# A change to a kernel

A Trainium2 kernel in raw Bass. Each change is traced through the code before it is run; then its result is given, and at the end why.

## The inputs

From the reference program:

~~~python
kernel_name = 'mk_lm_tower_d1_tok_ids1024_r4_ac8eb6'
~~~

The reference program's inputs, by name, type and shape:

~~~text
x: int32 [2, 2048]
L0_tok_emb: float32 [8000, 256]
L0_tok_wq: float32 [256, 256]
L0_tok_bq: float32 [256]
L0_tok_wk: float32 [256, 256]
L0_tok_bk: float32 [256]
L0_tok_wv: float32 [256, 256]
L0_tok_bv: float32 [256]
L0_tok_wo: float32 [256, 256]
L0_tok_bo: float32 [256]
L0_attn_f_in_w: float32 [1024, 256]
L0_attn_f_conv_w: float32 [512, 4]
L0_attn_f_conv_b: float32 [512]
L0_attn_f_xproj_w: float32 [48, 512]
L0_attn_f_dt_w: float32 [512, 16]
L0_attn_f_dt_b: float32 [512]
L0_attn_f_A_log: float32 [512, 16]
L0_attn_f_D: float32 [512]
L0_attn_f_out_w: float32 [256, 512]
L0_attn_b_in_w: float32 [1024, 256]
L0_attn_b_conv_w: float32 [512, 4]
L0_attn_b_conv_b: float32 [512]
L0_attn_b_xproj_w: float32 [48, 512]
L0_attn_b_dt_w: float32 [512, 16]
L0_attn_b_dt_b: float32 [512]
L0_attn_b_A_log: float32 [512, 16]
L0_attn_b_D: float32 [512]
L0_attn_b_out_w: float32 [256, 512]
L0_ffn_U1: float32 [256, 64]
L0_ffn_V1: float32 [64, 1024]
L0_ffn_b1: float32 [1024]
L0_ffn_U2: float32 [1024, 64]
L0_ffn_V2: float32 [64, 256]
L0_ffn_b2: float32 [256]
~~~

## The kernel

This version passes the check below. Parts that the changes do not touch are left out, as marked.

~~~python
import concourse.bass as bass
from concourse import mybir
from contextlib import ExitStack, contextmanager
import numpy as np
FP32 = mybir.dt.float32
BF16 = mybir.dt.bfloat16
I32 = mybir.dt.int32
U32 = mybir.dt.uint32
ALU = mybir.AluOpType
ACT = mybir.ActivationFunctionType
AX = mybir.AxisListType
P = 128
B, S, D = 2, 2048, 256
# ... lines 14 to 18 left out
PARTS = 3
# ... lines 20 to 23 left out
CH = 512
NC = S // CH
NT = S // P
KD = D // P
VW = 32
LN_EPS = 1e-5
DI, DS, DC, R = 512, 16, 4, 16
ND = DI // P
X_DT, X_B, X_C = 0, 32, 64
XPW = X_C + DS
# ... lines 34 to 37 left out
def semaphores(nc):
    taken = []
    def sem(name, start=ONE):
        taken.append(nc.alloc_semaphore(name=name))
# ... lines 42 to 47 left out
def identity(pool, tile, cleared, done):
    pool.memset(tile, 0.0).then_inc(cleared, 1)
    pool.wait_ge(cleared, ONE + 1)
    pool.affine_select(out=tile, in_=tile, compare_op=ALU.not_equal, fill=1.0, base=0,
                       pattern=[[-1, tile.shape[1]]], channel_multiplier=1).then_inc(done, 1)
def embed_and_project(nc, sem, x, emb, weights, biases, q_scr, k_scr, v_all):
    with ExitStack() as ctx:
# ... lines 55 to 71 left out
        parts = [sb(f"p_parts{n}", [P, 2, PARTS, KD, CH], BF16) for n in "qk"]
# ... lines 73 to 94 left out
        with nc.Block() as block:
            @block.sync
            def _(sp):
# ... lines 98 to 104 left out
                for b, c, n, buf in chunks(sp):
                    for a, scr in enumerate((q_scr, k_scr)):
                        sp.wait_ge(parts_ok[a], ONE + n + 1)
                        for i in range(PARTS):
                            dst = scr[i, bass.ds(b, 1), :, bass.ds(c * CH, CH)].rearrange("b (k p) s -> p (b k) s", p=P)
                            sp.dma_start(dst, parts[a][:, buf, i]).then_inc(stored[a][buf], 16)
# ... lines 111 to 172 left out
            def _(dve):
# ... lines 174 to 184 left out
                for b, c, n, buf in chunks(dve):
                    for a in range(2):
                        dve.wait_ge(full_ok[a], ONE + KD * n + KD)
                        dve.wait_ge(stored[a][buf], ONE + (n - buf) * 8 * PARTS)
                        part = [parts[a][:, buf, i] for i in range(PARTS)]
                        done = (n * 2 + a) * 3
                        nc.vector.tensor_copy(part[0], full[a][:, :, :]).then_inc(step, 1)
                        dve.wait_ge(step, ONE + done + 1)
                        nc.vector.tensor_tensor(rest[:, :, :], full[a][:, :, :], part[0], ALU.subtract).then_inc(step, 1)
                        dve.wait_ge(step, ONE + done + 2)
                        nc.vector.tensor_copy(part[1], rest[:, :, :]).then_inc(step, 1)
                        dve.wait_ge(step, ONE + done + 3)
                        nc.vector.tensor_tensor(part[2], rest[:, :, :], part[1], ALU.subtract).then_inc(parts_ok[a], 1)
                        dve.wait_ge(parts_ok[a], ONE + n + 1)
                    dve.wait_ge(v_mm, ONE + n + 1)
                    for g in range(H // HG):
                        cols = slice(g * HG * DK, (g + 1) * HG * DK)
# ... lines 202 to 206 left out
def weight_transposes(nc, sem, sb, ident, banks, dirs, win_scr, xp_scr, dtw_scr, ow_scr):
    win = sb("w_in", [P, 2, 2 * DI // P, D], FP32)
    xp = sb("w_xp", [R + 2 * DS, 2, DI], FP32)
    dtw = sb("w_dt", [P, 2, ND, R], FP32)
    ow = sb("w_out", [P, 2, KD, DI], FP32)
    win_t = sb("w_in_t", [P, 2, KD, 2 * DI], FP32)
    xp_t = sb("w_xp_t", [P, 2, ND, XPW], FP32)
    dtw_t = sb("w_dt_t", [R, 2, DI], FP32)
# ... lines 215 to 218 left out
    for z in range(2):
        for m in range(2 * DI // P):
            for k in range(KD):
                blocks.append((win[:, z, m, k * P:(k + 1) * P], P, P,
                               [(win_t[:, z, k, m * P:(m + 1) * P], 0, P)]))
        for k in range(ND):
            cols = slice(k * P, (k + 1) * P)
# ... lines 226 to 231 left out
    def load(eng):
        for z, w in enumerate(dirs):
            eng.dma_start(win[:, z], w["in_w"].rearrange("(m p) k -> p m k", p=P)).then_inc(loaded, 16)
# ... lines 235 to 262 left out
def attention(nc, sem, q_scr, k_scr, v_all, o_scr, weights):
    with ExitStack() as ctx:
# ... lines 265 to 308 left out
        def bank(i):
# ... lines 310 to 323 left out
        with nc.Block() as block:
            @block.sync
            def _(sp):
                def load(g, buf, heads=range(HG), parts=range(len(Q_PART))):
                    for h in heads:
                        for stack, scr, part in ((k_st, k_scr, K_PART), (q_st, q_scr, Q_PART)):
                            src = scr.rearrange("a b (g h d) s -> a (b g) h d s", h=HG, d=DK)
                            for i in parts:
                                a = part[i]
# ... lines 333 to 413 left out
            def _(pe):
                def max_blocks(m, buf, c, first, end, loads=None):
                    for i in range(first, end):
# ... lines 417 to 428 left out
                        nc.tensor.matmul(bank(i), q_st[0:KQ, buf, bass.ds(c, 1), h, st * P:(st + 1) * P].rearrange("p c n -> p (c n)"),
# ... lines 430 to 489 left out
                def body(g, buf, first, last):
                    pe.wait_ge(v_staged, ONE + g + 1)
                    pe.nop(nofuse=True)
                    chunk(g, buf, 0, None if first else 1 - buf, buf, AHEAD, True)
# ... lines 494 to 506 left out
            def _(act):
# ... lines 508 to 515 left out
                def chunk(g, c, first, with_neg):
                    e = g * NC + c
                    for t in range(NT):
                        if t >= 1 or not first:
# ... lines 520 to 526 left out
                        if t == 0 and not first:
# ... lines 528 to 534 left out
                def body(g, buf, first, last):
                    chunk(g, 0, first, True)
# ... lines 537 to 544 left out
            def _(dve):
                def maxima(m):
                    for i in range(BLK):
# ... lines 548 to 550 left out
                        nc.vector.reduce_max(mx[:, i // NC, i % NC:i % NC + 1], bank(i), AX.X).then_inc(m_maxed, 1)
# ... lines 552 to 560 left out
def normalize(nc, dve, h, stats, mv, std, rstd, xn, sems, n):
    step, mv_ok, std_ok, xn_ok = sems
    for t in range(4):
        last = nc.vector.bn_stats(stats[:, t], h[:, t])
# ... lines 565 to 568 left out
        last = nc.vector.bn_aggr(mv[:, t], stats[:, t])
# ... lines 570 to 573 left out
    for t in range(4):
        last = nc.vector.tensor_scalar(xn[:, t], h[:, t], mv[:, t, 0:1], rstd[:, t:t + 1], ALU.subtract, ALU.mult)
# ... lines 576 to 592 left out
def attention_out(nc, sem, o_scr, inv_scr, wo, bo, h_scr, xn_scr):
    with ExitStack() as ctx:
# ... lines 595 to 607 left out
        xn = sb("o_xn", [P, 2, 4, D], FP32)
# ... lines 609 to 622 left out
        with nc.Block() as block:
# ... lines 624 to 646 left out
            def _(pe):
                pe.wait_ge(w_in, ONE + 32)
                pe.wait_ge(ident_ok, ONE + 1)
                def transposes(n, buf):
                    pe.wait_ge(xn_ok, ONE + n + 1)
                    pe.wait_ge(t_ok, ONE + n - buf)
                    for t in range(4):
                        for k in range(KD):
                            last = nc.tensor.transpose(ps_t[:, buf, k, t * P:(t + 1) * P], xn[:, buf, t, k * P:(k + 1) * P],
# ... lines 656 to 688 left out
                    act.wait_ge(x_stored[buf], ONE + 16 * B * NC // 2)
            @block.vector
            def _(dve):
                def scale(n, buf):
                    dve.wait_ge(in_ok[buf], ONE + (n - buf) * 32 + 64)
                    dve.wait_ge(h_ps, ONE + n - buf)
                    nc.vector.tensor_tensor(o_n[:, buf], o_in[:, buf], inv[:, buf], ALU.mult).then_inc(on_ok, 1)
                def norm(n, buf):
                    dve.wait_ge(h_ps, ONE + n + 1)
                    dve.wait_ge(h_stored[buf], ONE + (n - buf) * 8)
                    nc.vector.tensor_tensor(h[:, buf], ps_h[:, buf], bias[:, None, :].to_broadcast([P, 4, D]),
                                            ALU.add).then_inc(h_ok, 1)
                    dve.wait_ge(h_ok, ONE + n + 1)
                    dve.wait_ge(t_ps, ONE + n - buf)
                    normalize(nc, dve, h[:, buf], stats, mv, std[:, :], rstd[:, :], xn[:, buf], (step, mv_ok, std_ok, xn_ok), n)
                dve.wait_ge(sums_in, ONE + 16 * NC)
                nc.vector.reciprocal(sums[:, :], sums[:, :]).then_inc(inv_ok, 1)
                dve.wait_ge(w_in, ONE + 32)
                in_steps(dve, scale, norm)
NX = 2
NA = 2
TILES = ND * DS
NTB = CH // P
NDA, NHS, NG, NBU = 5, 8, 4, 3
LAG = 4
X_DT, X_B, X_C = 0, 32, 64
XPW = X_C + DS
CQ = 2
CAP = 20.0
def mamba(nc, sem, dirs, win_scr, xp_scr, dtw_scr, xn_scr, y_scr, c_scr):
    with ExitStack() as ctx:
        def sb(name, shape, dt):
            return ctx.enter_context(nc.sbuf_tensor("m_" + name, shape, dt))
        def pb(name, shape, dt):
            return ctx.enter_context(nc.psum_tensor("m_" + name, shape, dt))
        def s_(name):
            return sem("m_" + name, 0)
        STEPS = 2 * B * NC
        LAST = STEPS * TILES
        def where(s):
            z, b, p = s // (B * NC), s // NC % B, s % NC
            return z, b, p, (NC - 1 - p if z else p)
        ident = sb("ident", [P, P], FP32)
        win = sb("win", [P, KD, 2 * DI], FP32)
        wxp = sb("wxp", [P, 2, ND, XPW], FP32)
        wdt = sb("wdt", [R, 2, DI], FP32)
        conv_w = sb("conv_w", [P, 2, ND, DC], FP32)
        cols = sb("cols", [P, 2, 3, ND], FP32)
        a_cur = sb("a_cur", [P, 2, ND, DS], FP32)
        taps = sb("taps", [P, 2, ND, DC, P], FP32)
        skips = sb("skips", [P, 2, ND, P], FP32)
        xn = sb("xn", [P, 2, KD, CH], FP32)
        xh = sb("xh", [P, ND, CH], FP32)
        halo = sb("halo", [P, ND, DC - 1], FP32)
        xc = sb("xc", [P, 2, ND, CH], FP32)
        zs = sb("zs", [P, 2, NTB, DI], FP32)
        ysb = sb("ysb", [P, ND, CH], FP32)
        proj = sb("proj", [XPW, 2, CH], FP32)
        bt = sb("bt", [P, 2, NTB, DS], FP32)
        delta = sb("delta", [P, 2, ND, CH], FP32)
        du = sb("du", [P, ND, CH], FP32)
        dut = sb("dut", [P, 2, NTB, DI], FP32)
        cb = sb("cb", [P, 2, CQ, CH], FP32)
        bu = sb("bu", [P, NBU, NTB, DI], FP32)
        da = sb("da", [P, NDA, CH], FP32)
        hs = sb("hs", [P, NHS, CH], FP32)
        g = sb("g", [P, NG, CH], FP32)
        carry = sb("carry", [P, DS, ND], FP32)
        ps_y = pb("ps_y", [P, ND, CH], FP32)
        ps_x = pb("ps_x", [P, NX, CH], FP32)
        ps_a = pb("ps_a", [P, NA, CH], FP32)
        cleared, ident_ok = sem("m_cleared"), sem("m_ident_ok")
        w_in, win_in, xn_in = s_("w_in"), s_("win_in"), [s_("xn_in0"), s_("xn_in1")]
        taps_ok, a_exp, a_ok = s_("taps_ok"), s_("a_exp"), s_("a_ok")
        filled, taken, conved = s_("filled"), s_("taken"), s_("conved")
        z_ok, x_ok, delta_ok, du_ok = s_("z_ok"), s_("x_ok"), s_("delta_ok"), s_("du_ok")
        capped, e_ok, ln_ok, halo_ok = s_("capped"), s_("e_ok"), s_("ln_ok"), s_("halo_ok")
        c_out, c_in = s_("c_out"), [s_("c_in0"), s_("c_in1")]
        bt_ok, da_ok, bu_ps, h_ok, carry_ok = s_("bt_ok"), s_("da_ok"), s_("bu_ps"), s_("h_ok"), s_("carry_ok")
        g_ok, summed, y_ok = s_("g_ok"), s_("summed"), s_("y_ok")
# ... lines 769 to 775 stand in the diff
        takes = {x: f + 1 for f, x in enumerate(by_act)}
        def evacuated(eng, f):
            u, j = order[f]
            if CONV <= j < YT:
                eng.wait_ge(conved, u * ND + j - CONV + 1)
            elif DELTA <= j < Z:
# ... lines 782 to 804 stand in the diff
            def _(sp):
# ... lines 806 to 817 stand in the diff
                def store_c(s):
                    sp.wait_ge(taken, takes[s, PROJ])
                    sp.dma_start(c_scr[s % 2], proj[X_C:X_C + DS, s % 2]).then_inc(c_out, 16)
                def load_c(s, h):
                    n = s * (DS // CQ) + h
                    if n >= 2:
                        sp.wait_ge(g_ok, (n - 1) * CQ * ND)
                    if h == 0:
                        sp.wait_ge(c_out, 16 * (s + 1))
                    sp.dma_start(cb[:, n % 2], c_scr[s % 2, h * CQ:(h + 1) * CQ].partition_broadcast(P)).then_inc(c_in[n % 2], 16)
                def store_y(s):
                    z, b, p, c = where(s)
                    sp.wait_ge(taken, takes[s + 2, YT + ND - 1])
                    sp.dma_start(y_scr[z][b, :, c * CH:(c + 1) * CH].rearrange("(k p) s -> p k s", p=P), ysb[:, :]).then_inc(stored, 16)
                load_xn(0)
                load_win(0)
                for z, w in enumerate(dirs):
                    sp.dma_start(conv_w[:, z], w["conv_w"].rearrange("(k p) c -> p k c", p=P)).then_inc(w_in, 16)
                    for i, name in enumerate(("conv_b", "dt_b", "D")):
                        sp.dma_start(cols[:, z, i], w[name].rearrange("(k p) -> p k", p=P),
                                     allow_slow_non_contiguous=True).then_inc(w_in, 16)
                    sp.dma_start(a_cur[:, z], w["A_log"].rearrange("(k p) n -> p k n", p=P)).then_inc(w_in, 16)
                    sp.dma_start(wxp[:, z], xp_scr[z]).then_inc(w_in, 16)
                    sp.dma_start(wdt[:, z], dtw_scr[z]).then_inc(w_in, 16)
                load_xn(1)
                store_c(0)
                load_c(0, 0)
                for s in range(STEPS):
                    load_c(s, 1)
                    if s + 2 < STEPS:
# ... lines 848 to 857 stand in the diff
                        load_c(s + 1, 0)
                store_y(STEPS - 1)
                sp.wait_ge(stored, 16 * STEPS)
            @block.gpsimd
            def _(pool):
                identity(nc.gpsimd, ident[:, :], cleared, ident_ok)
                def make_du(s):
                    pool.wait_ge(delta_ok, (s + 1) * ND)
                    pool.wait_ge(x_ok, s + 1)
                    if s:
                        pool.wait_ge(filled, number[s - 1, DUT + NTB - 1] + 1)
                    for dt in range(ND):
                        last = nc.gpsimd.tensor_tensor(du[:, dt], delta[:, s % 2, dt], xc[:, s % 2, dt], ALU.mult)
                    last.then_inc(du_ok, 1)
                make_du(0)
                for t in range(LAST):
                    s, k = divmod(t, TILES)
                    n = k // ND
                    quarter = s * (DS // CQ) + n // CQ
                    if k % (CQ * ND) == 0:
                        pool.wait_ge(c_in[quarter % 2], 16 * (quarter // 2 + 1))
                    if t >= NG:
                        pool.wait_ge(summed, t - NG + 1)
                    pool.wait_ge(h_ok, t + 1)
                    nc.gpsimd.tensor_tensor(g[:, t % NG], hs[:, t % NHS], cb[:, quarter % 2, n % CQ], ALU.mult).then_inc(g_ok, 1)
                    if k == DU_AT and s + 1 < STEPS:
# ... lines 884 to 905 stand in the diff
                            pe.wait_ge(y_ok, (s - 1) * ND)
                        for tb in range(NTB):
# ... lines 908 to 931 stand in the diff
                            last = nc.tensor.transpose(bank[:, tb * DS:(tb + 1) * DS], proj[X_B:X_B + DS, q, tb * P:(tb + 1) * P],
                                                       ident[X_B:X_B + DS, X_B:X_B + DS])
                    elif j < Z:
                        dt = j - DELTA
                        last = nc.tensor.matmul(bank, wdt[:, z, dt * P:(dt + 1) * P], proj[X_DT:X_DT + R, q], start=True, stop=True)
                    else:
                        tb = j - DUT
                        if tb == 0:
# ... lines 940 to 946 stand in the diff
                    pe.wait_ge(bt_ok, (s * DS + n + 1) * NTB)
                    if t >= NX:
                        pe.wait_ge(h_ok, t - NX + 1)
                    for tb in range(NTB):
                        last = nc.tensor.transpose(ps_x[:, t % NX, tb * P:(tb + 1) * P],
                                                   bu[:, (s * DS + n) % NBU, tb, i * P:(i + 1) * P], ident[:, :])
                    last.then_inc(bu_ps, 1)
                def add(t):
                    s, k = divmod(t, TILES)
                    n, i = divmod(k, ND)
                    if n == 0 and s:
                        pe.wait_ge(y_ok, (s - 1) * ND + i + 1)
                    pe.wait_ge(g_ok, t + 1)
                    for tb in range(NTB):
                        last = nc.tensor.matmul(ps_y[:, i, tb * P:(tb + 1) * P], g[:, t % NG, tb * P:(tb + 1) * P], ident[:, :],
# ... lines 962 to 987 stand in the diff
                    z, b, p, c = where(s if s < STEPS else 0)
                    q, f = s % 2, number[s, j]
                    bank = ps_a[:, f % NA]
                    if j == XH and s:
                        act.wait_ge(filled, number[s - 1, CONV + ND - 1] + 1)
                        if p:
                            act.wait_ge(taken, takes[s - 1, XH + ND - 1])
                            nc.scalar.activation(halo[:, :, :], xh[:, :, 0:DC - 1] if z else xh[:, :, CH - (DC - 1):CH], ACT.Copy
                                                 ).then_inc(halo_ok, 1)
                            act.wait_ge(halo_ok, s // NC * (NC - 1) + p)
                    act.wait_ge(filled, f + 1)
                    if j < CONV:
                        nc.scalar.activation(xh[:, j], bank, ACT.Copy).then_inc(taken, 1)
                    elif j < PROJ:
                        if j == YT and s > 2:
                            act.wait_ge(stored, 16 * (s - 2))
                        nc.scalar.activation(ysb[:, j - YT], bank, ACT.Copy).then_inc(taken, 1)
                    elif j == PROJ:
                        if s >= 2:
                            act.wait_ge(c_out, 16 * (s - 1))
                        nc.scalar.activation(proj[:, q], bank[0:XPW], ACT.Copy).then_inc(taken, 1)
                    elif j == BT:
                        nc.scalar.activation(bt[:, q].rearrange("p t n -> p (t n)"), bank[:, 0:NTB * DS], ACT.Copy).then_inc(taken, 1)
                    elif j < DUT:
                        nc.scalar.activation(zs[:, q, j - Z], bank, ACT.Copy).then_inc(taken, 1)
                    else:
                        nc.scalar.activation(dut[:, q, j - DUT], bank, ACT.Copy).then_inc(taken, 1)
                def silu_x(s):
                    act.wait_ge(conved, (s + 1) * ND)
                    nc.scalar.activation(xc[:, s % 2], xc[:, s % 2], ACT.Silu).then_inc(x_ok, 1)
                def silu_z(s):
                    act.wait_ge(taken, takes[s, Z + NTB - 1])
                    nc.scalar.activation(zs[:, s % 2], zs[:, s % 2], ACT.Silu).then_inc(z_ok, 1)
                def softplus(s, half):
                    dts = slice(half * 2, half * 2 + 2)
                    act.wait_ge(capped, s * ND + half * 2 + 2)
                    nc.scalar.activation(delta[:, s % 2, dts], delta[:, s % 2, dts], ACT.Exp).then_inc(e_ok, 1)
                    act.wait_ge(e_ok, s * 2 + half + 1)
                    nc.scalar.activation(delta[:, s % 2, dts], delta[:, s % 2, dts], ACT.Ln, bias=1.0).then_inc(ln_ok, 1)
                def stage_a(s, j):
                    if j == SILU:
                        if s < STEPS:
                            silu_x(s)
                        if s:
                            silu_z(s - 1)
                        nc.scalar.preload_act_table_set("natural_log_exp_and_others")
                    elif j >= SOFTPLUS:
                        if s < STEPS:
                            softplus(s, j - SOFTPLUS)
                    elif (s, j) in number:
                        take(s, j)
                act.wait_ge(w_in, 16 * 14)
                nc.scalar.activation(a_cur[:, :], a_cur[:, :], ACT.Exp).then_inc(a_exp, 1)
                act.wait_ge(a_exp, 1)
                nc.scalar.activation(a_cur[:, :], a_cur[:, :], ACT.Copy, scale=-1.0).then_inc(a_ok, 1)
                for k in sorted(ACT_AT):
                    stage_a(0, ACT_AT[k])
                def turn(m, tb):
                    s, n = divmod(m, DS)
                    if n == 0:
                        act.wait_ge(taken, takes[s, DUT + tb])
                    if m >= NBU:
                        act.wait_ge(bu_ps, (m - NBU + 1) * ND)
                    nc.scalar.activation(bu[:, m % NBU, tb], dut[:, s % 2, tb], ACT.Copy, scale=bt[:, s % 2, tb, n:n + 1]).then_inc(bt_ok, 1)
                act.wait_ge(a_ok, 1)
                for tb in range(NTB):
                    turn(0, tb)
                for t in range(LAST):
                    s, k = divmod(t, TILES)
                    n, i = divmod(k, ND)
                    z, q = where(s)[0], s % 2
                    if k == 0:
                        act.wait_ge(delta_ok, (s + 1) * ND)
                    if s * DS + n + 1 < STEPS * DS:
                        turn(s * DS + n + 1, i)
                    if t >= NDA:
                        act.wait_ge(h_ok, t - NDA + 1)
                    nc.scalar.activation(da[:, t % NDA], delta[:, q, i], ACT.Exp, scale=a_cur[:, z, i, n:n + 1]).then_inc(da_ok, 1)
                    if k in ACT_AT:
                        stage_a(s + 1, ACT_AT[k])
                for j in range(YT, PROJ):
                    take(STEPS + 1, j)
            @block.vector
            def _(dve):
                def take_conv(s, j):
                    z, b, p, c = where(s)
                    q, f = s % 2, number[s, j]
                    if s >= 2 and j == CONV:
                        dve.wait_ge(summed, (s - 1) * TILES)
                    dve.wait_ge(filled, f + 1)
                    nc.vector.tensor_scalar(xc[:, q, j - CONV], ps_a[:, f % NA], cols[:, z, 0, j - CONV:j - CONV + 1], None, ALU.add
                                            ).then_inc(conved, 1)
                def cap(s, dt):
                    q, f = s % 2, number[s, DELTA + dt]
                    if s >= 2 and dt == 0:
                        dve.wait_ge(du_ok, s - 1)
                    dve.wait_ge(filled, f + 1)
                    nc.vector.tensor_scalar(delta[:, q, dt], ps_a[:, f % NA], cols[:, where(s)[0], 1, dt:dt + 1], CAP, ALU.add, ALU.min
                                            ).then_inc(capped, 1)
                def join(s, dt):
                    q, f = s % 2, number[s, DELTA + dt]
                    dve.wait_ge(ln_ok, s * 2 + dt // 2 + 1)
                    nc.vector.scalar_tensor_tensor(out=delta[:, q, dt], in0=ps_a[:, f % NA], scalar=cols[:, where(s)[0], 1, dt:dt + 1],
                                                   in1=delta[:, q, dt], op0=ALU.add, op1=ALU.max).then_inc(delta_ok, 1)
                def stage_a(s, j):
                    if j >= JOIN:
                        join(s, j - JOIN)
                    elif j >= DELTA:
                        cap(s, j - DELTA)
# ... lines 1097 to 1105 left out
                for z in range(2):
                    for dt in range(ND):
                        for tap in range(DC):
                            last = nc.vector.tensor_scalar(taps[:, z, dt, tap], ident[:, :], conv_w[:, z, dt, tap:tap + 1], None, ALU.mult)
# ... lines 1110 to 1113 left out
                for k in sorted(DVE_AT):
                    stage_a(0, DVE_AT[k])
                for t in range(LAST):
# ... lines 1117 to 1119 left out
                    rev = slice(None, None, -1) if z else slice(None)
# ... lines 1121 to 1129 left out
                    if i == ND - 1 and p < NC - 1:
                        first = t % NHS - (ND - 1)
                        dve.wait_ge(h_ok, t + 1)
                        nc.vector.reduce_max(carry[:, n, :], hs[:, first:first + ND, end:end + 1], AX.X).then_inc(carry_ok, 1)
                    if s and k in range(GATE_AT, GATE_AT + ND):
                        gate(s - 1, k - GATE_AT)
                    if s + 1 < STEPS and k in DVE_AT:
                        stage_a(s + 1, DVE_AT[k])
                for i in range(ND):
                    gate(STEPS - 1, i)
def mamba_out_and_ffn(nc, sem, y_scr, ow_scr, h_scr, u1, v1, b1, u2, v2, b2, out):
    NF = FF // P
    NY = 2 * DI // P
    NCH = T // CH
    with ExitStack() as ctx:
# ... lines 1145 to 1159 left out
        xn = sb("xn", [P, 2, 4, D], FP32)
# ... lines 1161 to 1189 left out
        with nc.Block() as block:
# ... lines 1191 to 1207 left out
            def _(pe):
# ... lines 1209 to 1216 left out
                def transposes(n, buf):
                    pe.wait_ge(xn_ok, ONE + n + 1)
                    pe.wait_ge(t_ok, ONE + n)
                    for t in range(4):
                        for k in range(KD):
                            last = nc.tensor.transpose(ps_t[:, k, t * P:(t + 1) * P], xn[:, buf, t, k * P:(k + 1) * P], ident[:, :])
# ... lines 1223 to 1296 left out
            def _(dve):
                def norm(n, buf):
# ... lines 1299 to 1302 left out
                    normalize(nc, dve, h[:, buf], stats, mv, std[:, :], rstd[:, :], xn[:, buf], (step, mv_ok, std_ok, xn_ok), n)
# ... lines 1304 to 1317 left out
def lm_tower(nc, a, out):
# ... lines 1319 to 1326 left out
    y_scr = scratch("y_scr", [2, B, DI, S], FP32)
    win_scr = scratch("win_scr", [2, D, 2 * DI], FP32)
    xp_scr = scratch("xp_scr", [2, P, ND, XPW], FP32)
    dtw_scr = scratch("dtw_scr", [2, R, DI], FP32)
# ... lines 1331 to 1348 left out
def kernel(**inputs):
# ... lines 1350 to 1353 left out
    for name, value in inputs.items():
# ... lines 1355 to 1361 left out
~~~

## The check

Each version is built for the chip and then run in the instruction-level simulator with its race detector on. The run must end, and the outputs must be finite and agree with the reference within bounds. A version can fail by a data race, a semaphore race, a deadlock, NaN or inf, wrong values, a read of memory that it has not written, or a refusal by the build. The simulator fills memory that was never written with NaN and refuses most reads of bytes that still belong to an earlier tile. The race detector takes semaphore waits and drains, with what follows from them, as order. Queue order serves between TensorE's matmuls and transposes, except in the row-tile case below; on another engine it does not order a compute instruction's write after an earlier compute instruction's read, whatever the distance. It also counts as data races, when nothing orders them, two engines on one PSUM bank and 32-partition quadrant, reads included; two matmuls from different row tiles of one tiling mode into one bank and quadrant; and two Pool instructions in which different Q7 cores both read or both write the same 16 partitions, the cores being counted from each operand's start partition. A wait on an engine's compute instruction covers its earlier compute instructions. Most reads of SBUF or PSUM bytes last written under another tensor's name are refused, padding included.

## Change 1, to the kernel above

~~~diff
--- before.py
+++ after.py
@@ -769,7 +769,8 @@
         stored = s_("stored")
         XH, CONV, YT, PROJ, BT, DELTA, Z, DUT = 0, 4, 8, 12, 13, 14, 18, 22
         FILLS = 26
-        order = [(u, j) for u in range(STEPS + 2) for j in range(FILLS)
+        sequence = [*range(XH, YT), *range(PROJ, Z), *range(YT, PROJ), Z, *range(DUT, DUT + NTB), *range(Z + 1, DUT)]
+        order = [(u, j) for u in range(STEPS + 2) for j in sequence
                  if (2 <= u if YT <= j < PROJ else u < STEPS)]
         by_act = [(u, j) for u, j in order if not (CONV <= j < YT or DELTA <= j < Z)]
         number = {x: f for f, x in enumerate(order)}
@@ -782,23 +783,24 @@
                 eng.wait_ge(delta_ok, u * ND + j - DELTA + 1)
             else:
                 eng.wait_ge(taken, takes[u, j])
-        PE_AT = {1: XH, 3: XH + 1, 5: XH + 2, 7: XH + 3,
-                 9: CONV, 12: CONV + 1, 15: CONV + 2, 18: CONV + 3,
-                 20: YT, 21: YT + 1, 23: YT + 2, 24: YT + 3,
-                 27: PROJ, 30: BT, 31: DELTA, 33: DELTA + 1, 40: DELTA + 2, 41: DELTA + 3,
-                 48: Z, 49: Z + 1, 51: Z + 2, 52: Z + 3,
-                 54: DUT, 55: DUT + 1, 57: DUT + 2, 58: DUT + 3}
+        parts = {j: KD if j < CONV or Z <= j < DUT else DC if j < YT else ND if j == PROJ else 1 for j in sequence}
+        PE_FROM = {0: XH, 2: XH + 1, 4: XH + 2, 6: XH + 3,
+                   8: CONV, 12: CONV + 1, 16: CONV + 2, 20: CONV + 3,
+                   28: PROJ, 33: BT, 34: DELTA, 35: DELTA + 1, 40: DELTA + 2, 41: DELTA + 3,
+                   44: YT, 45: YT + 1, 46: YT + 2, 47: YT + 3, 48: Z,
+                   50: DUT, 51: DUT + 1, 52: DUT + 2, 53: DUT + 3, 54: Z + 1, 56: Z + 2, 58: Z + 3}
+        PE_AT = {k + part: (j, part) for k, j in PE_FROM.items() for part in range(parts[j])}
+        SKIP_AT = 5
         SILU, SOFTPLUS = FILLS, FILLS + 1
         ACT_AT = {5: XH, 7: XH + 1, 9: XH + 2, 11: XH + 3,
-                  23: YT, 24: SILU, 25: YT + 1, 26: YT + 2, 28: YT + 3,
-                  31: PROJ, 34: BT, 38: SOFTPLUS, 46: SOFTPLUS + 1,
-                  52: Z, 53: Z + 1, 55: Z + 2, 56: Z + 3,
-                  57: DUT, 58: DUT + 1, 60: DUT + 2, 61: DUT + 3}
+                  27: SILU, 35: PROJ, 37: BT, 39: SOFTPLUS, 45: SOFTPLUS + 1,
+                  48: YT, 49: YT + 1, 50: YT + 2, 51: YT + 3, 53: Z,
+                  54: DUT, 55: DUT + 1, 56: DUT + 2, 57: DUT + 3, 59: Z + 1, 61: Z + 2, 63: Z + 3}
         JOIN = FILLS
-        DVE_AT = {11: CONV, 14: CONV + 1, 17: CONV + 2, 20: CONV + 3,
-                  32: DELTA, 33: DELTA + 1, 37: JOIN, 38: JOIN + 1,
-                  41: DELTA + 2, 42: DELTA + 3, 45: JOIN + 2, 46: JOIN + 3}
-        DU_AT = 46
+        DVE_AT = {11: CONV, 15: CONV + 1, 19: CONV + 2, 23: CONV + 3,
+                  34: DELTA, 35: DELTA + 1, 37: JOIN, 38: JOIN + 1,
+                  40: DELTA + 2, 41: DELTA + 3, 43: JOIN + 2, 44: JOIN + 3}
+        DU_AT = 44
         GATE_AT = 2
         with nc.Block() as block:
             @block.sync
@@ -806,12 +808,12 @@
                 def load_xn(s):
                     z, b, p, c = where(s)
                     if s >= 2:
-                        sp.wait_ge(filled, number[s - 2, Z + ND - 1] + 1)
+                        sp.wait_ge(filled, number[s - 2, Z + NTB - 1] + 1)
                     sp.dma_start(xn[:, s % 2], xn_scr[b, :, c * CH:(c + 1) * CH].rearrange("(k p) s -> p k s", p=P)
                                  ).then_inc(xn_in[s % 2], 16)
                 def load_win(z):
                     if z:
-                        sp.wait_ge(filled, number[STEPS // 2 - 1, Z + ND - 1] + 1)
+                        sp.wait_ge(filled, number[STEPS // 2 - 1, Z + NTB - 1] + 1)
                     for half in range(2):
                         sp.dma_start(win[:, :, half * DI:(half + 1) * DI],
                                      win_scr[z][:, half * DI:(half + 1) * DI].rearrange("(k p) m -> p k m", p=P)).then_inc(win_in, 16)
@@ -848,10 +850,10 @@
                         load_xn(s + 2)
                     for h in range(2, DS // CQ):
                         load_c(s, h)
-                        if h == 4 and s > 0:
-                            store_y(s - 1)
-                        if h == 4 and s + 1 < STEPS:
+                        if h == 6 and s + 1 < STEPS:
                             store_c(s + 1)
+                    if s > 0:
+                        store_y(s - 1)
                     if s == STEPS // 2 - 2:
                         load_win(1)
                     if s + 1 < STEPS:
@@ -884,22 +886,21 @@
                         make_du(s + 1)
             @block.tensor
             def _(pe):
-                def fill(s, j):
+                def fill(s, j, part):
                     z, b, p, c = where(s if s < STEPS else 0)
                     q, f = s % 2, number[s, j]
                     bank = ps_a[:, f % NA]
-                    if f >= NA:
+                    first, final = part == 0, part == parts[j] - 1
+                    if f >= NA and first:
                         evacuated(pe, f - NA)
                     if j < CONV:
-                        if j == XH:
+                        if j == XH and first:
                             pe.wait_ge(xn_in[q], 16 * (s // 2 + 1))
                             pe.wait_ge(win_in, 16 * 2 * (z + 1))
-                        for k in range(KD):
-                            last = nc.tensor.matmul(bank, win[:, k, j * P:(j + 1) * P], xn[:, q, k], start=k == 0, stop=k == KD - 1)
+                        last = nc.tensor.matmul(bank, win[:, part, j * P:(j + 1) * P], xn[:, q, part], start=first, stop=final)
                     elif Z <= j < DUT:
                         tb = j - Z
-                        for k in range(KD):
-                            last = nc.tensor.matmul(bank, xn[:, q, k, tb * P:(tb + 1) * P], win[:, k, DI:2 * DI], start=k == 0, stop=k == KD - 1)
+                        last = nc.tensor.matmul(bank, xn[:, q, part, tb * P:(tb + 1) * P], win[:, part, DI:2 * DI], start=first, stop=final)
                     elif YT <= j < PROJ:
                         dt = j - YT
                         if dt == 0:
@@ -908,24 +909,22 @@
                             last = nc.tensor.transpose(bank[:, tb * P:(tb + 1) * P], zs[:, q, tb, dt * P:(dt + 1) * P], ident[:, :])
                     elif j < YT:
                         dt = j - CONV
-                        if dt == 0:
+                        if dt == 0 and first:
                             pe.wait_ge(taps_ok, 2 * z + 1)
                             pe.wait_ge(taken, takes[s, XH + ND - 1])
-                        nc.tensor.matmul(bank, taps[:, z, dt, DC - 1], xh[:, dt], start=True, stop=False)
-                        for tap in range(DC - 1):
-                            back = DC - 1 - tap
-                            here, there = (slice(0, CH - back), slice(back, CH)) if z else (slice(back, CH), slice(0, CH - back))
-                            last = nc.tensor.matmul(bank[:, here], taps[:, z, dt, tap], xh[:, dt, there],
-                                                    start=False, stop=p == 0 and tap == DC - 2)
-                        for tap in range(DC - 1 if p else 0):
+                        back = part
+                        here, there = (slice(0, CH - back), slice(back, CH)) if z else (slice(back, CH), slice(0, CH - back))
+                        last = nc.tensor.matmul(bank[:, here], taps[:, z, dt, DC - 1 - back], xh[:, dt, there],
+                                                start=first, stop=final and p == 0)
+                        for tap in range(DC - 1 if p and final else 0):
                             back = DC - 1 - tap
                             here, there = (slice(CH - back, CH), slice(0, back)) if z else (slice(0, back), slice(DC - 1 - back, DC - 1))
                             last = nc.tensor.matmul(bank[:, here], taps[:, z, dt, tap], halo[:, dt, there],
                                                     start=False, stop=tap == DC - 2)
                     elif j == PROJ:
-                        pe.wait_ge(x_ok, s + 1)
-                        for k in range(ND):
-                            last = nc.tensor.matmul(bank[0:XPW], wxp[:, z, k], xc[:, q, k], start=k == 0, stop=k == ND - 1)
+                        if first:
+                            pe.wait_ge(x_ok, s + 1)
+                        last = nc.tensor.matmul(bank[0:XPW], wxp[:, z, part], xc[:, q, part], start=first, stop=final)
                     elif j == BT:
                         pe.wait_ge(taken, takes[s, PROJ])
                         for tb in range(NTB):
@@ -940,7 +939,8 @@
                             pe.wait_ge(du_ok, s + 1)
                         for dt in range(ND):
                             last = nc.tensor.transpose(bank[:, dt * P:(dt + 1) * P], du[:, dt, tb * P:(tb + 1) * P], ident[:, :])
-                    last.then_inc(filled, 1)
+                    if final:
+                        last.then_inc(filled, 1)
                 def inject(t):
                     s, k = divmod(t, TILES)
                     n, i = divmod(k, ND)
@@ -962,26 +962,27 @@
                                                 is_transpose=True, start=n == 0 and tb == 0,
                                                 stop=n == DS - 1 and tb == NTB - 1)
                     last.then_inc(summed, 1)
-                    if n == 1:
+                    if n == SKIP_AT:
                         for tb in range(NTB):
                             nc.tensor.matmul(ps_y[:, i, tb * P:(tb + 1) * P], xc[:, s % 2, i, tb * P:(tb + 1) * P], skips[:, where(s)[0], i],
                                              start=False, stop=False)
                 pe.wait_ge(w_in, 16 * 14)
                 pe.wait_ge(ident_ok, ONE + 1)
                 pe.wait_ge(taps_ok, 2)
-                for j in range(FILLS):
+                for j in sequence:
                     if (0, j) in number:
-                        fill(0, j)
+                        for part in range(parts[j]):
+                            fill(0, j, part)
                 for t in range(LAST + LAG):
                     s, k = divmod(t, TILES)
                     if t < LAST:
                         inject(t)
                     if t >= LAG:
                         add(t - LAG)
-                    if t < LAST and k in PE_AT and (s + 1, PE_AT[k]) in number:
-                        fill(s + 1, PE_AT[k])
+                    if t < LAST and k in PE_AT and (s + 1, PE_AT[k][0]) in number:
+                        fill(s + 1, *PE_AT[k])
                 for j in range(YT, PROJ):
-                    fill(STEPS + 1, j)
+                    fill(STEPS + 1, j, 0)
             @block.scalar
             def _(act):
                 def take(s, j):
~~~

### Trace

1. The hunks, in order.
   - `sequence` reorders the fills to XH, CONV, PROJ, BT, DELTA, YT, Z, DUT, Z+1..Z+3. This renumbers `number`, `takes` and the `ps_a` bank `f % NA`.
   - `parts`, `PE_FROM`, `PE_AT`, `SKIP_AT`, `ACT_AT`, `DVE_AT` and `DU_AT` set a new timetable.
   - `load_xn` and `load_win` wait for `Z + NTB - 1`, with the same value, since NTB = ND = 4.
   - `store_c` moves to h == 6 and `store_y` goes after the h loop (`c_out`, `stored`, `c_scr`, `ysb`).
   - `fill` issues one part per call, with `filled` only on the final part. Convolution taps run in the order back = 0, 1, 2, 3.
   - The skip matmul moves from n == 1 to n == 5, and the callers follow. No buffer is added or resized.

2. Does the timetable cover every part once? Parts are XH 2, CONV 4, PROJ 4, Z 2, the others 1. PE slots are XH 0–7, CONV 8–23, PROJ 28–31, BT 33, DELTA 34, 35, 40, 41, YT 44–47, Z 48–49, DUT 50–53, and Z+1..3 54–59. No key collides. ACT takes XH 5, 7, 9, 11, PROJ 35, BT 37, YT 48–51, Z 53, DUT 54–57, Z+1..3 59, 61, 63. That is exactly `by_act` order, so each `takes` value counts the intended take.

3. Is the split accumulation right? `start=first` clears one `ps_a` bank, and the later parts carry start=False. Between parts the PE writes `ps_x` and `ps_y`, which are other banks. The Trainium skill's PSUM page says the clear is confined to the output's 2 KiB bank, so the open group survives. For back = 0, `slice(0, CH)` on both sides with tap 3 covers the bank, for z = 0 and z = 1 alike. Backs 1 to 3 use taps 2, 1, 0, the old pairs in reverse. Halo matmuls run at the final part and set `last` before `last.then_inc(filled, 1)`. With p == 0, `stop=final and p == 0` closes the group. Only rounding order changes.

4. Are the first-part waits enough? XH waits `xn_in`, `win_in`; CONV waits `taken` for XH+3, whose ACT queue predecessor includes the halo copy; PROJ waits `x_ok`. Later parts read the same ready operands. `evacuated(pe, f - NA)` runs at the first part, before any write to the bank. BT uses row tile 32; its bank was last CONV+3, whose `conved` wait implies `filled`. Different row tiles therefore do not meet in a bank unsynchronised.

5. Can PE block on an engine that needs PE? Early slots: XH+2 at 4 needs ACT 5; CONV at 8 needs XH+3 taken at ACT 11. ACT 11 waits `h_ok >= 7`, meaning h(6), and its `turn` for m = 3 needs `bu_ps >= 4`. PE has already injected tiles 0–8. CONV+2 at 16 needs DVE 11, and CONV+3 at 20 needs DVE 15, both fed by earlier fills. PROJ at 28 needs silu at ACT 27, after DVE 23.

6. Middle slots. BT at PE 33 needs PROJ taken at ACT 35, which waits `h_ok >= 31`; inject(33) precedes the fill. DELTA+1 at 35 evacuates BT, taken at ACT 37: `h_ok >= 33` and `bu_ps >= 32`, both available. DELTA+2 at 40 waits JOIN at DVE 37, which needs softplus at ACT 39 (`h_ok >= 35`, `capped` from DVE 34 and 35). YT at PE 44 waits JOIN+2 at DVE 43, which needs ACT 45: `h_ok >= 41`, `turn(12)` needs `bu_ps >= 40`, and `capped` came at DVE 41. YT+1 waits JOIN+3 at DVE 44; inject(44) was issued before that block. These close.

7. Late slots. YT+2 at 46 needs ACT 48 (`h_ok >= 44`, `bu_ps >= 44`); Z at 48 needs ACT 50. DUT at 50 needs ACT 51 and `du_ok`. Pool makes du after g(44), which needs `summed >= 41`, add(40) at PE 44: already issued. DUT+1 at 51 needs Z taken at ACT 53 (`h_ok >= 49`, `bu_ps >= 48`). Z+1 at 54 needs ACT 56 (`h_ok >= 52`, `bu_ps >= 52`), and tile 51 is injected. Z+3 at 58 needs ACT 59. The next XH at 0 needs ACT 61, where `turn(16, 1)` waits DUT+1, taken at ACT 55. No cycle.

8. Prologue and tail. For step 0, ACT sorted by slot gives XH, SILU, PROJ, BT, both softplus, Z, DUT, Z+1..3. DVE gives CONV, two caps, two joins, then two more of each. PE follows the same chain: DELTA+2 waits JOIN, Z waits JOIN+2, DUT waits `make_du(0)`. At the end, `(STEPS, YT)` and `(STEPS, YT + 1)` evacuate Z+2 and Z+3 of STEPS-1. The closing `fill(STEPS + 1, j, 0)` has one part each, hence final.

9. Does Z overwrite gated data? For u = s+1, YT transposes read `zs[(s+1) % 2]`, holding gate(s-1). ACT's Z take writes that half at slot 53 or later, after `filled` for Z, which follows all four YT fills. The first YT waits `y_ok` of gates 0..s-1, done at DVE 2–5. silu_z(s) at ACT 27 waits Z+3 of s, taken in the previous step. The order holds for Z and for Z+1..Z+3.

10. DMA moves. `load_c(s, 6)` waits g_ok 64s+40, then `store_c(s+1)` waits PROJ taken at ACT 35; `load_c(s, 7)` serves Pool tile 56. c_scr's parity was last read for step s-1, whose products `g_ok` covers. `store_y(s-1)` waits YT+3 taken at ACT 51, then `load_c(s+1, 0)` serves Pool tile 64. ACT's take of u = s+1 waits `stored` 16(s-1), which is store_y(s-2) in the previous SP iteration. So `ysb` is safe, and only one counted store is pending at that wait.

11. `load_xn` and `load_win`: Z+3 is now the last fill of a step, so its count covers all readers of xn and win. `load_win(1)` at s = STEPS/2-2 waits PE slot 59. SP's next load is for Pool tile 64, and the next XH waits `win_in`. Progress holds.

12. Skip at n == 5. Tiles 20–23 add `xc[s % 2]`, finished before PROJ of step s. `take_conv(s+2)` waits `summed >= (s+1) * TILES`, later than the skips. Gate waits come after tile 60 and beyond, so the skip is in the sum. PE's earlier `h_ok` waits cover the z = 1 skips, because DVE builds those before its h loop. The gate body is left out, but its inputs keep their places.

13. `bt` and `dut` rewrites: ACT must not overwrite what an older turn reads. Old turns raise `bt_ok`, PE injects wait it, and the takes wait later `filled` counts. `delta` rewrites at DVE 34 follow DVE's consumption of the older da tiles and `du_ok`. Closed.

14. No fault follows from the printed lines. The riskiest new access is ACT's Z take over the `zs` half that YT transposes; `act.wait_ge(filled, f + 1)` with YT ahead of Z in `sequence` closes it. The tightest progress point is YT at PE 44, freed by ACT 45. The forecast is a pass, with residual doubt in the omitted gate and scan lines.

Verdict before the run: it passes the check (chance of passing: 88 in 100).

### Result

The version passed the check.

## Why change 1 passed

A near version deadlocked:

~~~text
DeadlockException: Deadlock detected!
simulate(): machine quiescent with 26 timeline(s) still parked — deadlock:
  core 0 I-10228: parked on SemWait { wait: SyncWait { sync_type: semaphore, id: 110, ant_name: Some("m_taken"), wait_mode: sem_ge_imm, wait_value: Some(38), wait_reg: None }, receive_overhead_ns: 0 }
  core 0 I-10902: parked on SemWait { wait: SyncWait { sync_type: semaphore, id: 122, ant_name: Some("m_c_in1"), wait_mode: sem_ge_imm, wait_value: Some(112), wait_reg: None }, receive_overhead_ns: 8 }
[cut]
~~~

From that version to this one:

~~~diff
--- before.py
+++ after.py
@@ -851,8 +851,8 @@
                     for h in range(2, DS // CQ):
                         load_c(s, h)
-                        if h == 4 and s > 0:
-                            store_y(s - 1)
-                        if h == 4 and s + 1 < STEPS:
+                        if h == 6 and s + 1 < STEPS:
                             store_c(s + 1)
+                    if s > 0:
+                        store_y(s - 1)
                     if s == STEPS // 2 - 2:
                         load_win(1)
~~~

The place most easily broken is SP's queue. `store_y(s - 1)` waits `takes[s + 1, YT + ND - 1]`, and this change moves the YT fills to PE slots 44 to 47 and the takes to ACT slots 48 to 51. With the store after the `h` loop, `load_c(s, 7)` is already issued, so Pool has C rows through tile 63 of the step. The last YT fill, at slot 47, follows `add` of tile 43, so it needs no later row, and SP's next load serves the next step.

The near version kept the store at `h == 4`. At s = 1 its wait is `takes[2, YT + ND - 1]` = 14 + 14 + 4 + 2 + 4 = 38, the `m_taken` value in the message. `m_c_in1` at 112 = 16 * 7 is quarter 13, hence `load_c(1, 5)`, queued behind that store. Without it Pool cannot make step tile 40. PE at slot 44 runs `add` for that tile and waits `g_ok` before the first YT fill, so `taken` cannot reach 38. The message prints the two waits; the PE link is read from the code.

The same lines at `h == 4` were protected in the passing kernel by YT takes at slots 23 to 28. The rule comes from the code: SP issues in order, and a blocked wait holds every later load.

On a chip. No chip run of this version is shown, and a pass in the simulator leaves that open.

The trace in hindsight. The forecast was right. Step 10 decided it: it placed `load_c(s, 7)` before the store, which waits for ACT 51, and gave the next load as Pool tile 64. It did not ask what a store before `load_c(s, 5)` would have done, nor tie YT to `add` of tiles 40 to 43, and step 14 named the Z take over `zs` as riskiest instead. The slot and semaphore counts in steps 2, 5 and 6 recount correctly. Step 12's "Gate waits come after tile 60 and beyond" and its skip build, and step 13's account of `da` consumption, rested on left-out lines. The pass settles, for the simulator, the doubt about the gate and scan lines.

To carry over. When fills are moved later in a software timetable, recheck each in-order DMA queue: a store that waits for a moved take must stand after every load needed to reach that take.
